# A change to a kernel

A Trainium2 kernel in raw Bass. Each change is traced through the code before it is run; then its result is given, and at the end why.

## The inputs

From the reference program:

~~~python
kernel_name = 'mk_adaln_ffn_d2_seqx_r8_e47c89'
~~~

The reference program's inputs, by name, type and shape:

~~~text
x: float32 [32, 32, 256]
itok_B_0_7: int32 [32]
fside_8xS_0: float32 [8, 32]
L0_cond_weights: float32 [8, 32, 32]
L0_ffn_gate_w: float32 [32, 256]
L0_ffn_w11: float32 [32, 128, 256]
L0_ffn_w33: float32 [32, 128, 256]
L0_ffn_w22: float32 [32, 256, 128]
L0_ffn_sw1: float32 [256, 256]
L0_ffn_sw2: float32 [256, 256]
L0_ffn_sw3: float32 [256, 256]
L1_cond_weights: float32 [8, 32, 32]
L1_ffn_w_up: float32 [512, 256]
L1_ffn_w_down: float32 [256, 512]
~~~

## The kernel

This version passes the check below. Parts that the changes do not touch are left out, as marked.

~~~python
from contextlib import ExitStack
import numpy as np
import concourse.bass as bass
from concourse import mybir
P = 128
B, S, D = 32, 32, 256
N = B * S
NT = N // P
NPAIR = NT // 2
BPT = P // S
KD = D // P
SUBJ = 8
E, INTER = 32, 128
GROUPS, TOPK_G, TOPK = 8, 4, 6
ROUTE_SCALE = 2.5
# ... lines 16 to 18 left out
XTILES = N * TOPK // P
XSTEPS = XTILES // 2
PAIRS_MAX = XTILES + E - 1
PAIRS = -(-PAIRS_MAX // 16) * 16
UNROLL = 8
XR = 4
LOOKUP = 8
YR = 3
XKEEP = 36
SPARE = 12
ROW = D + E
STEPS = PAIRS // 2
# ... lines 31 to 33 left out
ADDED = 3
# ... lines 35 to 40 left out
UP = 512
# ... lines 42 to 46 left out
F16 = mybir.dt.float16
BF16 = mybir.dt.bfloat16
I32 = mybir.dt.int32
# ... lines 50 to 63 stand in the diff
            return ctx.enter_context(nc.sbuf_tensor(name, shape, dt))
        def sem(name):
            return ctx.enter_context(nc.semaphore(name))
        ps = ctx.enter_context(nc.psum_tensor("ps", [P, 8, 512], F32))
        X = sb("X", [P, NT, D])
        cst = sb("cst", [P, C_END])
# ... lines 70 to 75 stand in the diff
        lowerb = sb("lowerb", [P, P], BF16)
        onesb = sb("onesb", [P, P], BF16)
        ones = sb("ones", [P, P])
# ... lines 79 to 107 stand in the diff
        ends = sb("ends", [P, 2, E])
        first_last = sb("first_last", [P, 2, E])
        spans = sb("spans", [P, E])
# ... lines 111 to 115 left out
        table = sb("table", [1, 3, PAIRS], I32)
# ... lines 117 to 126 left out
        W = sb("W", [P, EA, WCOLS])
# ... lines 128 to 165 left out
        q2T = wt_area[:, 0:512].bitcast(BF16).rearrange("p (t a n) -> p t a n", t=2, a=KU)
        tern = wflat[:, E * WCOLS:E * WCOLS + KD * UP].bitcast(BF16).rearrange("p (n c) -> p n c", n=2)
        amax1, m1, qs1, fsq, guard2, amax2, m2, qs2, f2 = (
# ... lines 169 to 176 stand in the diff
        sums_psum, x_ready = named("sums_psum x_ready")
        filled, cond_ready, rows_psum, rows_ready, xT_psum, xT_ready, logits_psum, scores_ready = named(
            "filled cond_ready rows_psum rows_ready xT_psum xT_ready logits_psum scores_ready")
        w_abs_ready, w_tot_psum, w_inv_ready, w_t_ready, tern_ready = named("w_abs_ready w_tot_psum w_inv_ready w_t_ready tern_ready")
        sgu, ssg, sh, sy = named("sh_gu_ready sh_sg_ready sh_h_ready sh_y_done")
        base_ready, chosen_ready, rank_psum, place_ready, pair_ready, table_psum, table_ready, tile8_ready, token_tile_ready, hot_ready, hot_used, slots_ready = named(
            "base_ready chosen_ready rank_psum place_ready pair_ready table_psum table_ready tile8_ready token_tile_ready hot_ready hot_used slots_ready")
# ... lines 184 to 187 left out
        up_psum, r_ready, r2_ready, mixed_ready, f_psum = named("up_psum r_ready r2_ready mixed_ready f_psum")
        qs2_ready, q2t_ready, q2T_psum, q2T_ready, d_psum, final_ready = named(
            "qs2_ready q2t_ready q2T_psum q2T_ready d_psum final_ready")
# ... lines 191 to 196 stand in the diff
        WCHUNK = 4
        W_FIRST = 2 * WCHUNK
        flat2 = "p t c -> p (t c)"
        xf_tiles = xf_dram.rearrange("(i p) d -> p i d", p=P)
        def pairs_in(s):
# ... lines 202 to 212 stand in the diff
                sp.dma_start(W[:, e:e + WCHUNK, :], experts[e:e + WCHUNK].rearrange("e p c -> p e c")).then_inc(w_in, 16)
            for e in range(0, W_FIRST, WCHUNK):
                load_experts(e)
            sp.wait_ge(rows_ready, NT)
# ... lines 217 to 222 stand in the diff
                sp.wait_ge(y_out[s % YR], 16 * (s // YR + 1))
                sp.sem_inc(stored, 1)
            for s in range(STEPS):
                n = pairs_in(s)
                sp.wait_ge(y_copied, s + 1)
                if s == BLANK_STEP:
                    sp.wait_ge(blank, 16 * BLANKS)
                sp.dma_start(y_rows[:, s, 0:n, :], yv[:, s % YR, 0:n * D].rearrange("p (t d) -> p t d", t=n)).then_inc(y_out[s % YR], 16)
# ... lines 231 to 236 left out
                if s == XSTEPS - 2:
                    sp.wait_ge(w_col_ready, XSTEPS)
                    sp.dma_start(up_s, w_up).then_inc(wq_in, 16)
                    sp.dma_start(down_s, w_down).then_inc(wq_in, 16)
            landed(STEPS - 1)
            for i in range(NT):
                sp.wait_ge(final_ready, i + 1)
                sp.dma_start(out[i], X[:, i, :]).then_inc(out_done, 16)
            sp.wait_ge(out_done, 16 * NT)
        @block.gpsimd
        def _(pool):
            nc.gpsimd.memset(ones[:, :], 1.0)
            nc.gpsimd.memset(onesb[:, :], 1.0)
# ... lines 250 to 259 stand in the diff
                                                 bass.IndirectOffsetOnAxis(slot_token[:, 2 * s + t:2 * s + t + 1], 0)
                                                 ).then_inc(xg_in[s % XR], 16)
            pool.wait_ge(xf_out, 16)
# ... lines 263 to 268 left out
            def fetch_rows(i, k):
                nc.gpsimd.indirect_dma_start(yg(i, k), None, y_dram,
                                             bass.IndirectOffsetOnAxis(fetch[:, i, TOPK - 1 - k:TOPK - k], 0)).then_inc(yg_in[i][k], 16)
# ... lines 272 to 294 left out
        def front(i):
            return ps[:, (0, 1, 6)[i % 3], 0:D]
        def halfbank(b):
            return ps[:, b, :].rearrange("p (t c) -> p t c", t=2)
# ... lines 299 to 310 stand in the diff
                for t in range(2):
                    for k in range(KD):
# ... lines 313 to 325 stand in the diff
                    for k in range(KD):
                        at = k * 256 + c * INTER
                        mm = T.matmul(halfbank(4 + s % 2)[:, c, :], W[:, e, at:at + INTER], xT[:, k, q * 256:(q + 1) * 256],
                                      start=(k == 0), stop=(k == KD - 1))
                mm.then_inc(sgu, 1)
            def sh_down(s):
                e, q = E + s // NPAIR, s % NPAIR
                pe.wait_ge(sh, s + 1)
                for t in range(2):
                    mm = T.matmul(halfbank(q)[:, t, :], h[:, s % 2, t, :], W[:, e, 512:512 + D],
                                  start=(e == E and t == 0), stop=(e == EA - 1), skip_group_check=True)
                mm.then_inc(sy, 1)
            def ranks():
                pe.wait_ge(chosen_ready, 1)
                T.matmul(ps[:, 7, 256:512], lowerb[:, :], chosen[:, :, :].rearrange("p i e -> p (i e)"), start=True, stop=False)
                for j in range(NT - 1):
                    mm = T.matmul(ps[:, 7, 256 + (j + 1) * E:512].rearrange("p (i e) -> p i e", e=E), onesb[:, :],
                                  chosen[:, j, :].unsqueeze(1).broadcast_to([P, NT - 1 - j, E]),
                                  start=False, stop=(j == NT - 2))
                for j in range(NT):
                    mm = T.matmul(ps[:, 7, 0:E], onesb[:, :], chosen[:, j, :], start=(j == 0), stop=(j == NT - 1))
                mm.then_inc(rank_psum, 1)
            def table_rows():
                pe.wait_ge(pair_ready, 1)
                for n in range(3):
                    mm = T.matmul(ps[0:1, 6, n * PAIRS:(n + 1) * PAIRS], pair_of[:, n:n + 1], ident[:, 0:PAIRS], start=True, stop=True)
                mm.then_inc(table_psum, 1)
            def invert(i):
                pe.wait_ge(token_tile_ready, i + 1)
                for k in range(TOPK):
                    mm = T.matmul(ps[:, 7, 0:XTILES], hot_row[:, i, :, k], token_tile[:, i, :, k],
                                  start=(i == 0 and k == 0), stop=(i == NT - 1 and k == TOPK - 1))
                mm.then_inc(hot_used, 1)
            def latest():
                pe.wait_ge(latest_ready, 1)
                T.transpose(ps[0:NT * 8, 5, 0:P], turn8[:, :, :].rearrange("p i k -> p (i k)"), ident).then_inc(late_psum, 1)
            def latest_row():
                pe.wait_ge(late_ready, 1)
                T.matmul(ps[0:1, 5, P:P + NT * 8], late[:, :], ident[0:NT * 8, 0:NT * 8], start=True, stop=True).then_inc(row_psum, 1)
            pe.wait_ge(sw_in, 16)
# ... lines 366 to 394 stand in the diff
                for t in range(2):
                    for k in range(KD):
                        at = (2 * t + k) * P
                        mm = T.transpose(ps[:, s % 2, at:at + P], xg[:, s % XR, t, k * P:(k + 1) * P], ident)
                mm.then_inc(xa_psum, 1)
            def gate_up(s, xs):
                pe.wait_ge(w_now_ready, s + 1)
                pe.wait_ge(xgT_ready, min(s + 1, XSTEPS))
                for t in range(pairs_in(s)):
                    for c in range(2):
                        for k in range(KD):
                            at = k * 256 + c * INTER
                            mm = T.matmul(halfbank(2 + s % 2)[:, t, c * P:(c + 1) * P], w_now[:, s % 2, t, at:at + INTER],
                                          xgT[:, bass.ds(xs[t], 1), k, :], start=(k == 0), stop=(k == KD - 1))
                mm.then_inc(gu_ready, 1)
            def down(s, es):
# ... lines 411 to 413 left out
                for t in range(pairs_in(s)):
                    mm = T.matmul(halfbank(6 + s % 2)[:, t, :], h[:, s % 2, t, :],
                                  W[:, bass.ds(es[t], 1), 512:512 + D], start=True, stop=True)
                mm.then_inc(y_psum, 1)
# ... lines 418 to 420 left out
            pe.wait_ge(w_in, 16 * (E // WCHUNK))
            pe.wait_ge(base_ready, NPAIR - 1)
# ... lines 423 to 425 left out
            pe.wait_ge(base_ready, NPAIR)
            for s0 in range(0, STEPS, LOOKUP):
                es = looked_up(mybir.EngineType.PE, 0, s0, s0 + LOOKUP, E - 1)
                for u in range(LOOKUP):
# ... lines 430 to 442 left out
                    if s == XSTEPS + 5:
                        pe.wait_ge(w_abs_ready, 2)
                        T.matmul(ps[:, 5, 256:258], ones[:, :], w_abs[:, :], start=True, stop=True).then_inc(w_tot_psum, 1)
            def sums(i):
                if i >= 3:
                    pe.wait_ge(q1T_ready, i - 2)
                for k in range(ADDED, TOPK):
                    pe.wait_ge(yg_in[i][k], 16)
                    mm = T.matmul(front(i), ident, yg(i, k), start=(k == ADDED), stop=(k == TOPK - 1))
                mm.then_inc(sums_psum, 1)
            def condition1(i):
                pe.wait_ge(x_ready, i + 1)
                if i == 0:
                    pe.wait_ge(cond_ready, NPAIR + NPAIR)
                for a in range(KD):
                    mm = T.matmul(front(i)[:, a * P:(a + 1) * P], X[:, i, a * P:(a + 1) * P], cond_bd[:, 1, i, :],
# ... lines 459 to 464 stand in the diff
                mm.then_inc(hd_psum, 1)
            def turn1(i):
                pe.wait_ge(q1t_ready, i + 1)
                for k in range(KD):
                    mm = T.transpose(front(i)[:, k * P:(k + 1) * P], q1t[:, i, k * P:(k + 1) * P], ident)
                mm.then_inc(q1T_psum, 1)
            def up(i):
# ... lines 472 to 476 left out
                for m in range(KU):
                    for k in range(KD):
                        mm = T.matmul(ps[:, 2 + i % 2, m * P:(m + 1) * P], tern[:, 0, k * UP + m * P:k * UP + (m + 1) * P],
                                      q1T[:, k, i * P:(i + 1) * P], start=(k == 0), stop=(k == KD - 1))
                mm.then_inc(up_psum, 1)
            def hadamard2(i):
# ... lines 483 to 485 left out
                for a in range(KU):
                    mm = T.matmul(ps[:, 4 + i % 2, a * P:(a + 1) * P], r4[i % 2][:, a, :], had, start=True, stop=True)
                mm.then_inc(f_psum, 1)
            def turn2(i):
                pe.wait_ge(q2t_ready, i + 1)
                for a in range(KU):
                    mm = T.transpose(ps[:, 4 + i % 2, a * P:(a + 1) * P], q2t[:, i % 2, a * P:(a + 1) * P], ident)
                mm.then_inc(q2T_psum, 1)
            def down2(i):
# ... lines 495 to 497 left out
                for a in range(KU):
                    mm = T.matmul(ps[:, 7, 0:D], q2T[:, i % 2, a, :], tern[:, 1, a * D:(a + 1) * D],
                                  start=(a == 0), stop=(a == KU - 1))
                mm.then_inc(d_psum, 1)
            pe.wait_ge(y_copied, STEPS)
            for j in range(NT + 4):
                for step, lag in ((down2, 4), (sums, 0), (turn2, 3), (turn1, 1), (hadamard2, 2), (condition1, 0), (up, 1), (hadamard1, 0)):
                    if 0 <= j - lag < NT:
                        step(j - lag)
# ... lines 507 to 517 stand in the diff
                A.activation(sg[:, s % 2, :, :].rearrange(flat2), halfbank(4 + s % 2)[:, 0, :], ACT.Silu).then_inc(ssg, 1)
            def scale_tile(i):
                act.wait_ge(hot_ready, i + 1)
                A.activation(token_tile[:, i, :, :], hot_tile[:, i, :, :], ACT.Copy, scale=token[:, i:i + 1]
                             ).then_inc(token_tile_ready, 1)
# ... lines 523 to 536 stand in the diff
                if s >= 2:
                    act.wait_ge(gu_ready, s - 1)
                for t in range(pairs_in(s)):
                    ins = A.copy(w_now[:, s % 2, t, :], W[:, bass.ds(es[t], 1), 0:KD * 2 * INTER].rearrange("p a c -> p (a c)"))
                ins.then_inc(w_now_ready, 1)
            def copy_in(s):
                act.wait_ge(xa_psum, s + 1)
                at = 2 * s % XKEEP
                if 2 * s == XKEEP - 2 * NT:
                    act.wait_ge(cond_ready, NPAIR + NPAIR)
                if 2 * s >= XKEEP:
                    act.wait_ge(gu_ready, (2 * s + 1 - XKEEP + E - 1) // 2 + 1)
                A.copy(xgT_area[:, at * D:(at + 2) * D], ps[:, s % 2, :]).then_inc(xgT_ready, 1)
            def silu(s):
                act.wait_ge(gu_ready, s + 1)
                n = pairs_in(s)
                A.activation(sg[:, s % 2, 0:n, :], halfbank(2 + s % 2)[:, 0:n, 0:INTER], ACT.Silu).then_inc(sg_ready, 1)
            act.wait_ge(table_ready, 1)
            es = looked_up(mybir.EngineType.Activation, 0, 0, LOOKUP, E - 1)
            act.wait_ge(w_in, 16 * (E // WCHUNK))
# ... lines 557 to 563 left out
            for s0 in range(0, STEPS, LOOKUP):
                for u in range(LOOKUP):
# ... lines 566 to 575 left out
                    if XSTEPS + 7 <= s < XSTEPS + 11:
                        n, half = divmod(s - XSTEPS - 7, 2)
                        part = w_t[:, n, half * 512:half * 512 + 512]
                        act.wait_ge(w_inv_ready, 1)
                        A.activation(part, part, ACT.Identity, bias=magic[:, :], scale=w_inv[:, n:n + 1]).then_inc(w_t_ready, 1)
            def copy_xc(i):
                act.wait_ge(xc_psum, i + 1)
                A.copy(xcT[:, :, i * P:(i + 1) * P], front(i).rearrange("p (a n) -> p a n", a=KD)).then_inc(xcT_ready, 1)
# ... lines 584 to 587 left out
            def copy_q1(i):
                act.wait_ge(q1T_psum, i + 1)
                A.activation(q1T[:, :, i * P:(i + 1) * P], front(i).rearrange("p (k n) -> p k n", k=KD), ACT.Identity,
                             bias=neg_magic[:, :]).then_inc(q1T_ready, 1)
            def squared_relu(i):
# ... lines 593 to 595 left out
                A.activation(r[i % 2], ps[:, 2 + i % 2, :].rearrange("p (m n) -> p m n", m=KU), ACT.Relu).then_inc(r_ready, 1)
                act.wait_ge(r_ready, i + 1)
                A.activation(r2[i % 2], r[i % 2], ACT.Square).then_inc(r2_ready, 1)
# ... lines 599 to 604 left out
            def copy_q2(i):
# ... lines 606 to 608 left out
                A.activation(q2T[:, i % 2, :, :], ps[:, 4 + i % 2, :].rearrange("p (a n) -> p a n", a=KU), ACT.Identity,
                             bias=neg_magic[:, :]).then_inc(q2T_ready, 1)
# ... lines 611 to 615 left out
        def _(v):
            chained = [0]
            def link(ins):
                chained[0] += 1
                ins.then_inc(dve_chain, 1)
                v.wait_ge(dve_chain, chained[0])
            V = nc.vector
            def bc(ap, dims, shape):
# ... lines 624 to 648 stand in the diff
                              ).then_inc(xT_ready, 1)
            def sh_mul(s):
                v.wait_ge(ssg, s + 1)
                V.tensor_tensor(h[:, s % 2, :, :].rearrange(flat2), sg[:, s % 2, :, :].rearrange(flat2), halfbank(4 + s % 2)[:, 1, :],
                                ALU.mult).then_inc(sh, 1)
            def base(q):
                v.wait_ge(sy, SH - NPAIR + q + 1)
                V.tensor_tensor(X[:, 2 * q:2 * q + 2, :].rearrange(flat2), ps[:, q, :], X[:, 2 * q:2 * q + 2, :].rearrange(flat2),
                                ALU.add).then_inc(base_ready, 1)
            groups = [P, NT, GROUPS, E // GROUPS]
            def grouped(t):
                return t[:, :, :].rearrange("p i (g m) -> p i g m", g=GROUPS)
            v.wait_ge(scores_ready, 1)
            link(V.tensor_reduce(gmax[:, :, 0:GROUPS], grouped(scores), AX.X, ALU.max))
            for i in range(NT):
                ins = V.max(gtop[:, i, :], gmax[:, i, 0:GROUPS])
# ... lines 665 to 687 stand in the diff
            rank = ps[:, 7, 256:512].rearrange("p (i e) -> p i e", e=E)
            link(V.tensor_tensor_scan(ends[:, 1, :], ones[:, 0:E], ps[:, 7, 0:E], 0.0, ALU.mult, ALU.add))
            link(V.scalar_tensor_tensor(base1, ends[:, 1, :], 1.0, ps[:, 7, 0:E], ALU.add, ALU.subtract))
# ... lines 691 to 697 stand in the diff
            def tile_below(out, turned, at):
                link(V.tensor_scalar(turned, at, 1.0 / P, -0.5 - 0.5 / P, ALU.mult, ALU.add))
                return V.tensor_scalar(out, turned, MAGIC, MAGIC, ALU.add, ALU.subtract)
            link(tile_below(tile8[:, :, :], turn8[:, :, :], place8[:, :, :]))
# ... lines 702 to 707 stand in the diff
                link(V.scalar_tensor_tensor(spans[:, :], last, 1.0, first, ALU.add, ALU.subtract))
                link(V.tensor_tensor_scan(pairs_end[:, :], ones[:, 0:E], spans[:, :], 0.0, ALU.mult, ALU.add))
                link(V.tensor_tensor(pairs_from[:, :], pairs_end[:, :], spans[:, :], ALU.subtract))
                link(V.tensor_tensor(shift[:, :], pairs_from[:, :], first, ALU.subtract))
                V.tensor_scalar(begun[:, 0, :], pairs_end[:, :], token[:, 0:1], None, ALU.is_le)
                link(V.scalar_tensor_tensor(begun[:, 1, :], pairs_from[:, :], token[:, 0:1], shift[:, :], ALU.is_le, ALU.mult))
                V.tensor_reduce(pair_of[:, 0:1], begun[:, 0, :], AX.X, ALU.add)
                link(V.tensor_reduce(pair_of[:, 3:4], begun[:, 1, :], AX.X, ALU.max))
                V.tensor_scalar(pair_of[:, 0:1], pair_of[:, 0:1], float(E - 1), None, ALU.min)
                link(V.tensor_scalar(pair_of[:, 3:4], pair_of[:, 3:4], -1.0, token[:, 0:1], ALU.mult, ALU.add))
                link(V.tensor_scalar(pair_of[:, 3:4], pair_of[:, 3:4], float(XTILES - 1), None, ALU.min))
                link(V.tensor_scalar(pair_of[:, 4:5], pair_of[:, 3:4], float(XKEEP), -float(XKEEP), ALU.is_ge, ALU.mult))
                V.tensor_tensor(pair_of[:, 1:2], pair_of[:, 3:4], pair_of[:, 4:5], ALU.add)
                V.scalar_tensor_tensor(pair_of[:, 2:3], pair_of[:, 3:4], float(E), pair_of[:, 0:1], ALU.mult, ALU.add).then_inc(pair_ready, 1)
            def tables():
                v.wait_ge(table_psum, 1)
                V.tensor_copy(table[:, :, :], ps[0:1, 6, 0:3 * PAIRS].rearrange("p (r j) -> p r j", r=3)).then_inc(table_ready, 1)
            def one_hot(i):
# ... lines 726 to 737 stand in the diff
                link(V.tensor_tensor(srep[:, :, :], chosen[:, :, :], bc(shift[:, :], [1], [P, NT, E]), ALU.mult))
                link(V.tensor_tensor(place[:, :, :], place[:, :, :], srep[:, :, :], ALU.add))
            def sorted_rows():
                for i in range(NT):
                    ins = V.max(place8[:, i, :], place[:, i, :])
                link(ins)
                V.tensor_scalar(fetch[:, :, :], place8[:, :, :], 1.0, None, ALU.subtract).then_inc(fetch_ready, 1)
            def latest_pairs():
                tile_below(turn8[:, :, :], turn8[:, :, :], place8[:, :, :]).then_inc(latest_ready, 1)
            def latest():
                v.wait_ge(late_psum, 1)
                V.tensor_reduce(late[:, :], ps[0:NT * 8, 5, 0:P], AX.X, ALU.max).then_inc(late_ready, 1)
            def marks():
                v.wait_ge(row_psum, 1)
                link(V.tensor_scalar(step_f[:, :, :].rearrange("p i k -> p (i k)"), ps[0:1, 5, P:P + NT * 8], 0.5, -0.25, ALU.mult, ALU.add))
                link(V.tensor_scalar(step_f[:, :, :], step_f[:, :, :], MAGIC, MAGIC - 1.0, ALU.add, ALU.subtract))
                for k in range(EARLY):
                    ins = V.tensor_scalar(mark[:, k, :], step_f[:, :, TOPK - 1 - k], 1.0, float(STEPS), ALU.max, ALU.min)
                ins.then_inc(mark_ready, 1)
            for i in range(NT):
# ... lines 758 to 770 stand in the diff
            sh_mul(7)
            base(2)
            base(3)
            def weight_sum(n):
                v.wait_ge(wq_in, 32)
                V.tensor_reduce(w_abs[:, n:n + 1], (up_s, down_s)[n], AX.X, ALU.add, apply_absolute_value=True).then_inc(w_abs_ready, 1)
            def weight_scales():
                v.wait_ge(w_tot_psum, 1)
                link(V.tensor_scalar(w_tot[:, :], ps[:, 5, 256:258], 1.0 / (UP * D), EPS, ALU.mult, ALU.max))
                V.reciprocal(w_inv[:, :], w_tot[:, :]).then_inc(w_inv_ready, 1)
                link(V.scalar_tensor_tensor(up_sq[:, :], w_tot[:, 0:1], float(D) ** -1 * float(UP) ** -0.5, w_tot[:, 0:1], ALU.mult, ALU.mult))
                link(V.reciprocal(up_guard[:, :], up_sq[:, :]))
                V.tensor_scalar(up_guard[:, :], up_guard[:, :], EPS / QMAX, None, ALU.mult)
            def ternary(b):
                n, half = divmod(b, 2)
                at = slice(half * 512, half * 512 + 512)
                v.wait_ge(w_t_ready, b + 1)
# ... lines 788 to 796 stand in the diff
            def mul(s):
                v.wait_ge(sg_ready, s + 1)
                n = pairs_in(s)
                V.tensor_tensor(h[:, s % 2, 0:n, :], sg[:, s % 2, 0:n, :], halfbank(2 + s % 2)[:, 0:n, INTER:], ALU.mult
                                ).then_inc(h_ready, 1)
            def copy_y(s, at):
# ... lines 803 to 806 left out
                for t in range(pairs_in(s)):
                    ins = V.tensor_scalar(yv[:, s % YR, t * D:(t + 1) * D], halfbank(6 + s % 2)[:, t, :],
                                          w_cols[:, bass.ds(at[t], 1)], None, ALU.mult)
                ins.then_inc(y_copied, 1)
# ... lines 811 to 813 left out
            for s0 in range(0, STEPS, LOOKUP):
                at = looked_up(mybir.EngineType.DVE, 2, s0, s0 + LOOKUP, XTILES * E - 1)
# ... lines 816 to 840 left out
            for k in range(ADDED):
                for i in range(NT):
                    v.wait_ge(yg_in[i][k], 16)
                    ins = V.tensor_tensor(X[:, i, :], X[:, i, :], yg(i, k), ALU.add)
                link(ins)
            def add(i):
                v.wait_ge(sums_psum, i + 1)
                V.tensor_tensor(X[:, i, :], front(i), X[:, i, :], ALU.add).then_inc(x_ready, 1)
            def stats1(i):
                v.wait_ge(hd_psum, i + 1)
                at = slice(i, i + 1)
                link(V.tensor_reduce(amax1[:, at], front(i), AX.X, ALU.max, apply_absolute_value=True))
                link(V.tensor_scalar(m1[:, at], amax1[:, at], EPS * float(D) ** 0.5, 1.0 / QMAX, ALU.max, ALU.mult))
                V.reciprocal(qs1[:, at], m1[:, at]).then_inc(qs1_ready, 1)
            def factors1(i):
                v.wait_ge(qs1_ready, i + 1)
                at = slice(i, i + 1)
                V.scalar_tensor_tensor(fsq[:, at], m1[:, at], up_sq[:, :], m1[:, at], ALU.mult, ALU.mult)
                V.scalar_tensor_tensor(guard2[:, at], qs1[:, at], up_guard[:, :], qs1[:, at], ALU.mult, ALU.mult)
            def mix(i):
# ... lines 861 to 867 left out
                V.tensor_tensor(c[:, 1, :, :], b[:, 0, :, :], b[:, 1, :, :], ALU.subtract).then_inc(mixed_ready, 1)
            def stats2(i):
                v.wait_ge(f_psum, i + 1)
                at = slice(i, i + 1)
                link(V.tensor_reduce(amax2[:, at], ps[:, 4 + i % 2, :], AX.X, ALU.max, apply_absolute_value=True))
                link(V.scalar_tensor_tensor(m2[:, at], amax2[:, at], 1.0 / QMAX, guard2[:, at], ALU.mult, ALU.max))
                V.reciprocal(qs2[:, at], m2[:, at]).then_inc(qs2_ready, 1)
                V.scalar_tensor_tensor(f2[:, at], m2[:, at], w_tot[:, 1:2], fsq[:, at], ALU.mult, ALU.mult)
            def final(i):
                v.wait_ge(d_psum, i + 1)
                V.scalar_tensor_tensor(X[:, i, :], ps[:, 7, 0:D], f2[:, i:i + 1], X[:, i, :], ALU.mult, ALU.add).then_inc(final_ready, 1)
# ... lines 879 to 882 left out
def hadamard(n):
    m = np.ones((1, 1), np.float32)
    while m.shape[0] < n:
        m = np.block([[m, m], [m, -m]])
    return m
def constants():
    c = np.zeros((P, C_END), np.float32)
    c[:, C_ID:C_ID + P] = np.eye(P)
    c[:, C_HAD:C_HAD + 3 * P] = np.concatenate([hadamard(P), hadamard(P), -hadamard(P)], 1)
# ... lines 892 to 897 stand in the diff
    import concourse.bacc as _bacc
    from concourse.bass_utils import run_bass_kernel_spmd as _run
# ... lines 900 to 907 stand in the diff
        return np.swapaxes(t, -3, -2)
    def expert(w1, w3, w2):
        gu = np.concatenate([inward(w1), inward(w3)], -1).reshape(-1, P, KD * 2 * INTER)
        return np.concatenate([gu, np.swapaxes(w2, -1, -2)], -1)
    sw = [a["L0_ffn_sw1"].reshape(SHARED, INTER, D), a["L0_ffn_sw3"].reshape(SHARED, INTER, D),
# ... lines 913 to 923 stand in the diff
    }
    arrays = {k: np.ascontiguousarray(v) for k, v in arrays.items()}
    nc = _bacc.Bacc("TRN2", target_bir_lowering=False, num_devices=1)
    aps = {k: nc.dram_tensor(f"in_{k}", v.shape, mybir.dt.from_np(v.dtype), kind="ExternalInput").ap() for k, v in arrays.items()}
    out = nc.dram_tensor("out_0", (NT, P, D), F32, kind="ExternalOutput").ap()
    xf_dram = nc.dram_tensor("xf_rows", (N, ROW), F32).ap()
    y_dram = nc.dram_tensor("y_rows", (P * PAIRS, D), F32).ap()
    build(nc, out=out, xf_dram=xf_dram, y_dram=y_dram, **aps)
    res = _run(nc, [{f"in_{k}": v for k, v in arrays.items()}], core_ids=[0])
    return res.results[0]["out_0"].reshape(B, S, D)
~~~

## The check

Each version is built for the chip and then run in the instruction-level simulator with its race detector on. The run must end, and the outputs must be finite and agree with the reference within bounds. A version can fail by a data race, a semaphore race, a deadlock, NaN or inf, wrong values, a read of memory that it has not written, or a refusal by the build. The simulator fills memory that was never written with NaN and refuses most reads of bytes that still belong to an earlier tile.

## Change 1, to the kernel above

~~~diff
--- before.py
+++ after.py
@@ -50,14 +50,17 @@
 ALU = mybir.AluOpType
 ACT = mybir.ActivationFunctionType
 AX = mybir.AxisListType
-C_ID = 0
-C_HAD = C_ID + P
-C_LOWER = C_HAD + 3 * P
+C_DELTA = 0
+C_OWN = C_DELTA + S
+C_DIAG = C_OWN + 2
+C_TOKEN = C_DIAG + BPT
+C_ID = C_TOKEN + NT
+C_LOWER = C_ID + P
 C_IOTA = C_LOWER + P
-C_DIAG = C_IOTA + P
-C_TOKEN = C_DIAG + BPT
-C_END = C_TOKEN + NT
-def build(nc, x, subj_rows, bias, gate, experts, cond, w_up, w_down, consts, out, xf_dram, y_dram):
+C_HAD = C_IOTA + P
+C_END = C_HAD + 3 * P
+SELS = 2 * S + 2
+def build(nc, x, subj_rows, gate, experts, cond, w_up, w_down, consts, out, xf_dram, y_dram):
     ctx = ExitStack()
     with ctx:
         def sb(name, shape, dt=F32):
@@ -70,6 +73,7 @@
         ident, had, lower = (cst[:, c:c + P] for c in (C_ID, C_HAD, C_LOWER))
         had_rows = [cst[:, C_HAD + a * P:C_HAD + (a + 2) * P] for a in range(KD)]
         iota = cst[:, C_IOTA:C_IOTA + P]
+        delta = cst[:, C_DELTA:C_DELTA + S]
         diag = cst[:, C_DIAG:C_DIAG + BPT]
         token = cst[:, C_TOKEN:C_TOKEN + NT]
         identb = sb("identb", [P, P], BF16)
@@ -79,29 +83,28 @@
         iota_k = sb("iota_k", [P, P, TOPK], F16)
         magic = sb("magic", [P, 1])
         neg_magic = sb("neg_magic", [P, 1])
-        subj = sb("subj", [P, NT], I32)
-        subj_f = sb("subj_f", [P, NT])
-        subj_mask = sb("subj_mask", [P, NT, SUBJ])
-        bias_s = sb("bias_s", [P, SUBJ])
-        bias_t = sb("bias_t", [P, NT, SUBJ])
+        subj = sb("subj", [P, B], I32)
+        subj_f = sb("subj_f", [P, B])
         bias_row = sb("bias_row", [P, NT])
-        cond_w = sb("cond_w", [P, 2, SUBJ, S])
-        cond_sel = sb("cond_sel", [P, 2, NT, S])
+        cond_w = sb("cond_w", [P, 2, SELS])
+        cond_sel = sb("cond_sel", [P, NT, S])
         cond_bd = sb("cond_bd", [P, 2, NT, P])
         gate_s = sb("gate_s", [P, KD, E])
         xgT_area = sb("xgT_area", [P, XKEEP * D])
         xgT = xgT_area[:, :].rearrange("p (t k n) -> p t k n", t=XKEEP, k=KD)
         rows_area, xT_area = (xgT_area[:, (XKEEP - n * NT) * D:(XKEEP - n * NT + NT) * D] for n in (2, 1))
+        own = xgT_area[:, 0:2 * B * S].rearrange("p (h b c) -> p h b c", h=2, b=B)
         rows = rows_area.rearrange("p (i d) -> p i d", i=NT)
         xT = xT_area.rearrange("p (k n) -> p k n", k=KD)
         scores = sb("scores", [P, NT, E])
         gmax = sb("gmax", [P, NT, 2 * GROUPS])
         gtop = sb("gtop", [P, NT, 8])
         grep = sb("grep", [P, NT, 2 * GROUPS])
-        gmask = sb("gmask", [P, NT, GROUPS])
-        smask = sb("smask", [P, NT, E])
+        smask_pad = sb("smask_pad", [P, NT, E + 8])
+        smask = smask_pad[:, :, 0:E]
         stop8 = sb("stop8", [P, NT, 8])
-        srep = sb("srep", [P, NT, E])
+        srep_pad = sb("srep_pad", [P, NT, E + 8])
+        srep = srep_pad[:, :, 0:E]
         chosen = sb("chosen", [P, NT, E], BF16)
         wsum = sb("wsum", [P, NT])
         wrec = sb("wrec", [P, NT])
@@ -169,8 +172,8 @@
             sb(n, [P, NT]) for n in "amax1 m1 qs1 fsq guard2 amax2 m2 qs2 f2".split())
         def named(names):
             return [sem(name) for name in names.split()]
-        cst_in, small_in, x_in, gate_in, wq_in, sw_in, w_in, xf_out, out_done = named(
-            "cst_in small_in x_in gate_in wq_in sw_in w_in xf_out out_done")
+        cst_in, ident_in, had_in, small_in, x_in, gate_in, wq_in, sw_in, w_in, xf_out, out_done, own_ready, sel_psum, bias_ready, sel_kept = named(
+            "cst_in ident_in had_in small_in x_in gate_in wq_in sw_in w_in xf_out out_done own_ready sel_psum bias_ready sel_kept")
         xg_in = named(" ".join(f"xg_in{u}" for u in range(XR)))
         y_out = named(" ".join(f"y_out{u}" for u in range(YR)))
         yg_in = [named(" ".join(f"yg_in{i}_{k}" for k in range(TOPK))) for i in range(NT)]
@@ -191,6 +194,7 @@
         blank, cw_ready, cw_out, latest_ready, late_psum, late_ready, row_psum, mark_ready = named(
             "blank cw_ready cw_out latest_ready late_psum late_ready row_psum mark_ready")
         stored = sem("stored")
+        cw_part, wrec_ready = named("cw_part wrec_ready")
         dve_chain = sem("dve_chain")
         block = ctx.enter_context(nc.Block())
         SH = SHARED * NPAIR
@@ -202,11 +206,10 @@
             return LAST_PAIRS if s == STEPS - 1 else 2
         @block.sync
         def _(sp):
-            sp.dma_start(cst[:, :], consts).then_inc(cst_in, 16)
             sp.dma_start(subj[:, :], subj_rows).then_inc(small_in, 16)
-            sp.dma_start(bias_s[:, :], bias).then_inc(small_in, 16)
-            sp.dma_start(cond_w[:, :, :, :], cond).then_inc(small_in, 16)
-            sp.dma_start(X[:, :, :], x).then_inc(x_in, 16)
+            sp.dma_start(cst[:, 0:C_ID], consts[:, 0:C_ID]).then_inc(cst_in, 16)
+            sp.dma_start(cond_w[:, :, :], cond).then_inc(small_in, 16)
+            sp.dma_start(cst[:, C_ID:C_HAD], consts[:, C_ID:C_HAD]).then_inc(ident_in, 16)
             sp.dma_start(gate_s[:, :, :], gate).then_inc(gate_in, 16)
             sp.dma_start(W[:, E:EA, :], experts[E:EA].rearrange("e p c -> p e c")).then_inc(sw_in, 16)
             def load_experts(e):
@@ -217,6 +220,7 @@
             sp.dma_start(xf_tiles[:, :, 0:D], rows[:, :, :]).then_inc(xf_out, 16)
             for e in range(W_FIRST, E, WCHUNK):
                 load_experts(e)
+            sp.dma_start(cst[:, C_HAD:C_END], consts[:, C_HAD:C_END]).then_inc(had_in, 16)
             y_rows = y_dram.rearrange("(s t p) d -> p s t d", p=P, t=2)
             expert_rows = experts.rearrange("e p (c d) -> (e p c) d", d=D)
             def landed(s):
@@ -250,10 +254,16 @@
             nc.gpsimd.memset(magic[:, :], MAGIC)
             nc.gpsimd.memset(neg_magic[:, :], -MAGIC)
             nc.gpsimd.memset(gmax[:, :, GROUPS:], -1.0)
-            pool.wait_ge(cst_in, 16)
+            nc.gpsimd.memset(smask_pad[:, :, E:], -9.0)
+            pool.wait_ge(ident_in, 16)
             nc.gpsimd.tensor_copy(identb[:, :], ident)
             nc.gpsimd.tensor_copy(lowerb[:, :], lower)
             nc.gpsimd.tensor_copy(iota_k[:, :, :], iota.unsqueeze(2).broadcast_to([P, P, TOPK])).then_inc(filled, 1)
+            pool.wait_ge(wrec_ready, 1)
+            nc.gpsimd.tensor_tensor(scores[:, :, :], scores[:, :, :], chosen[:, :, :], ALU.mult).then_inc(cw_part, 1)
+            pool.wait_ge(cw_part, 1)
+            nc.gpsimd.tensor_tensor(scores[:, :, :], scores[:, :, :], wrec[:, :].unsqueeze(2).broadcast_to([P, NT, E]), ALU.mult
+                                    ).then_inc(cw_ready, 1)
             def gather(s):
                 for t in range(2):
                     nc.gpsimd.indirect_dma_start(xg[:, s % XR, t, :], None, xf_dram,
@@ -299,12 +309,21 @@
         @block.tensor
         def _(pe):
             T = nc.tensor
-            pe.wait_ge(x_in, 16)
-            for i in range(NT):
+            def choose(i):
+                pe.wait_ge(own_ready, i // 4 + 1)
+                if i == 0:
+                    pe.wait_ge(small_in, 32)
+                for n in range(2):
+                    mm = T.matmul(ps[:, 6 + i // 4, i % 4 * SELS:(i % 4 + 1) * SELS], own[:, n, i * BPT:(i + 1) * BPT, :].rearrange("p b c -> p (b c)"),
+                                  cond_w[:, n, :], start=(n == 0), stop=(n == 1))
+                mm.then_inc(sel_psum, 1)
+            def condition0(i):
+                pe.wait_ge(x_in, 16 * (i // 4 + 1))
                 pe.wait_ge(cond_ready, i // 2 + 1)
                 T.matmul(halfbank(i // 2)[:, i % 2, :], cond_bd[:, 0, i, :], X[:, i, :], start=True, stop=True).then_inc(rows_psum, 1)
-            pe.wait_ge(filled, 1)
-            for q in range(NPAIR):
+            def turn_rows(q):
+                if q == 0:
+                    pe.wait_ge(ident_in, 16)
                 pe.wait_ge(rows_ready, 2 * q + 2)
                 if q >= 2:
                     pe.wait_ge(xT_ready, q - 1)
@@ -313,13 +332,33 @@
                         at = k * 256 + t * P
                         mm = T.transpose(ps[:, 4 + q % 2, at:at + P], rows[:, 2 * q + t, k * P:(k + 1) * P], ident)
                 mm.then_inc(xT_psum, 1)
-            pe.wait_ge(gate_in, 16)
+            def logits(q):
+                if q == 0:
+                    pe.wait_ge(gate_in, 16)
+                    pe.wait_ge(sel_kept, 1)
+                pe.wait_ge(xT_ready, q + 1)
+                for i in (2 * q, 2 * q + 1):
+                    for k in range(KD):
+                        mm = T.matmul(ps[:, 7, i * E:(i + 1) * E], xT[:, k, i * P:(i + 1) * P], gate_s[:, k, :],
+                                      start=(k == 0), stop=(k == KD - 1))
+                mm.then_inc(logits_psum, 1)
             for i in range(NT):
-                pe.wait_ge(xT_ready, i // 2 + 1)
-                for k in range(KD):
-                    mm = T.matmul(ps[:, 7, i * E:(i + 1) * E], xT[:, k, i * P:(i + 1) * P], gate_s[:, k, :],
-                                  start=(k == 0), stop=(k == KD - 1))
-            mm.then_inc(logits_psum, 1)
+                choose(i)
+            for i in range(4):
+                condition0(i)
+            turn_rows(0)
+            condition0(4)
+            condition0(5)
+            turn_rows(1)
+            condition0(6)
+            condition0(7)
+            logits(0)
+            turn_rows(2)
+            logits(1)
+            turn_rows(3)
+            logits(2)
+            logits(3)
+            pe.wait_ge(filled, 1)
             def sh_gate_up(s):
                 e, q = E + s // NPAIR, s % NPAIR
                 for c in range(2):
@@ -366,29 +405,27 @@
             sh_gate_up(0)
             sh_gate_up(1)
             sh_down(0)
-            ranks()
             sh_gate_up(2)
             sh_down(1)
+            ranks()
             sh_gate_up(3)
             sh_down(2)
             sh_gate_up(4)
             pe.wait_ge(place_ready, 1)
-            invert(0)
-            invert(1)
             sh_down(3)
-            invert(2)
-            invert(3)
+            for i in range(4):
+                invert(i)
             sh_gate_up(5)
             for i in range(4, NT):
                 invert(i)
             sh_down(4)
             sh_gate_up(6)
+            sh_down(5)
             table_rows()
-            sh_down(5)
             sh_gate_up(7)
+            sh_down(6)
             pe.wait_ge(table_ready, 1)
             xs = looked_up(mybir.EngineType.PE, 1, 0, LOOKUP, XKEEP - 1)
-            sh_down(6)
             sh_down(7)
             def turn_in(s):
                 pe.wait_ge(xg_in[s % XR], 32 * (s // XR + 1))
@@ -459,6 +496,8 @@
                                   start=True, stop=True)
                 mm.then_inc(xc_psum, 1)
             def hadamard1(i):
+                if i == 0:
+                    pe.wait_ge(had_in, 16)
                 pe.wait_ge(xcT_ready, i + 1)
                 for a in range(KD):
                     mm = T.matmul(front(i), xcT[:, a, i * P:(i + 1) * P], had_rows[a], start=(a == 0), stop=(a == KD - 1))
@@ -507,11 +546,15 @@
         @block.scalar
         def _(act):
             A = nc.scalar
+            for n in range(2):
+                A.dma_start(X[:, n * 4:n * 4 + 4, :], x[:, n * 4:n * 4 + 4, :]).then_inc(x_in, 16)
             for i in range(NT):
                 act.wait_ge(rows_psum, i // 2 * 2 + 2)
+                if i % 4 == 0:
+                    act.wait_ge(bias_ready, i // 4 + 1)
                 A.activation(rows[:, i, :], halfbank(i // 2)[:, i % 2, :], ACT.Identity, bias=bias_row[:, i:i + 1]
                              ).then_inc(rows_ready, 1)
-            act.wait_ge(logits_psum, 1)
+            act.wait_ge(logits_psum, NPAIR)
             A.activation(scores[:, :, :].rearrange("p i e -> p (i e)"), ps[:, 7, 0:NT * E], ACT.Sigmoid).then_inc(scores_ready, 1)
             def sh_silu(s):
                 act.wait_ge(sgu, s + 1)
@@ -523,14 +566,13 @@
             for s in range(4):
                 sh_silu(s)
             scale_tile(0)
-            scale_tile(1)
             sh_silu(4)
-            for i in range(2, NT):
+            for i in range(1, NT):
                 scale_tile(i)
-                if i == 3:
+                if i == 2:
                     act.wait_ge(cw_ready, 1)
                     A.dma_start(xf_tiles[:, :, D:ROW], scores[:, :, :]).then_inc(cw_out, 16)
-                if i == 4:
+                if i == 5:
                     sh_silu(5)
             sh_silu(6)
             def copy_w(s, es):
@@ -624,25 +666,29 @@
                 for d in dims:
                     ap = ap.unsqueeze(d)
                 return ap.broadcast_to(shape)
+            v.wait_ge(small_in, 16)
+            link(V.tensor_copy(subj_f[:, :], subj[:, :]))
             v.wait_ge(cst_in, 16)
-            v.wait_ge(small_in, 48)
-            link(V.tensor_copy(subj_f[:, :], subj[:, :]))
-            link(V.tensor_tensor(subj_mask[:, :, :], bc(subj_f[:, :], [2], [P, NT, SUBJ]), bc(iota[:, 0:SUBJ], [1], [P, NT, SUBJ]),
-                                 ALU.is_equal))
-            link(V.tensor_tensor(bias_t[:, :, :], bc(bias_s[:, :], [1], [P, NT, SUBJ]), subj_mask[:, :, :], ALU.mult))
-            V.tensor_reduce(bias_row[:, :], bias_t[:, :, :], AX.X, ALU.add)
-            def spread(area):
-                return area.rearrange("p (i n s) -> p i n s", i=NT, n=SUBJ)
-            def condition(layer, cond_t, i0, n):
-                at = slice(i0, i0 + n)
-                link(V.tensor_tensor(cond_t[:, at, :, :], bc(cond_w[:, layer, :, :], [1], [P, n, SUBJ, S]),
-                                     bc(subj_mask[:, at, :], [3], [P, n, SUBJ, S]), ALU.mult))
-                link(V.tensor_reduce(cond_sel[:, layer, at, :], cond_t[:, at, :, :].rearrange("p i n s -> p i s n"), AX.X, ALU.add))
-                V.tensor_tensor(cond_bd[:, layer, at, :].rearrange("p i (j s) -> p i j s", j=BPT),
-                                bc(cond_sel[:, layer, at, :], [2], [P, n, BPT, S]),
-                                bc(bc(diag, [1], [P, n, BPT]), [3], [P, n, BPT, S]), ALU.mult).then_inc(cond_ready, 1)
-            for i in range(0, NT, 2):
-                condition(0, spread(xgT_area[:, 0:NT * D]), i, 2)
+            for part in range(2):
+                at = slice(part * B // 2, (part + 1) * B // 2)
+                for n in range(2):
+                    ins = V.scalar_tensor_tensor(own[:, n, at, :], bc(subj_f[:, at], [2], [P, B // 2, S]), cst[:, C_OWN + n:C_OWN + n + 1],
+                                                 bc(delta, [1], [P, B // 2, S]), ALU.is_equal, ALU.mult)
+                ins.then_inc(own_ready, 1)
+            def spread(layer, sel, i0):
+                at = slice(i0, i0 + 2)
+                V.tensor_tensor(cond_bd[:, layer, at, :].rearrange("p i (j s) -> p i j s", j=BPT), bc(sel, [2], [P, 2, BPT, S]),
+                                bc(bc(diag, [1], [P, 2, BPT]), [3], [P, 2, BPT, S]), ALU.mult).then_inc(cond_ready, 1)
+            def chosen_weights(n):
+                return ps[:, 6 + n, 0:4 * SELS].rearrange("p (i c) -> p i c", i=4)
+            for n in range(2):
+                v.wait_ge(sel_psum, 4 * n + 4)
+                spread(0, chosen_weights(n)[:, 0:2, 0:S], 4 * n)
+                V.tensor_copy(bias_row[:, 4 * n:4 * n + 4], chosen_weights(n)[:, :, 2 * S]).then_inc(bias_ready, 1)
+                spread(0, chosen_weights(n)[:, 2:4, 0:S], 4 * n + 2)
+            for n in range(2):
+                ins = V.tensor_copy(cond_sel[:, 4 * n:4 * n + 4, :], chosen_weights(n)[:, :, S:2 * S])
+            ins.then_inc(sel_kept, 1)
             for q in range(NPAIR):
                 v.wait_ge(xT_psum, q + 1)
                 V.tensor_copy(xT[:, :, q * 256:(q + 1) * 256], ps[:, 4 + q % 2, :].rearrange("p (k n) -> p k n", k=KD)
@@ -665,23 +711,24 @@
             link(ins)
             link(V.memset(gtop[:, :, TOPK_G:], -1.0))
             for i in range(NT):
-                ins = V.match_replace(grep[:, i, :], gtop[:, i, :], gmax[:, i, :], -2.0)
+                ins = V.match_replace(grep[:, i, :], gtop[:, i, :], gmax[:, i, :], 4.0)
             link(ins)
-            link(V.tensor_scalar(gmask[:, :, :], grep[:, :, 0:GROUPS], 0.0, None, ALU.is_lt))
-            link(V.tensor_tensor(grouped(smask), grouped(scores), bc(gmask[:, :, :], [3], groups), ALU.mult))
-            link(V.tensor_scalar(gmask[:, :, :], gmask[:, :, :], 1.0, None, ALU.subtract))
+            link(V.scalar_tensor_tensor(smask.rearrange("p i (g m) -> p i g m", g=GROUPS), bc(grep[:, :, 0:GROUPS], [3], groups), 2.0, grouped(scores),
+                                        ALU.subtract, ALU.min))
             sh_mul(0)
-            link(V.tensor_tensor(grouped(smask), grouped(smask), bc(gmask[:, :, :], [3], groups), ALU.add))
+            v.wait_ge(filled, 1)
             for i in range(NT):
-                ins = V.max(stop8[:, i, :], smask[:, i, :])
+                ins = V.max(stop8[:, i, :], smask_pad[:, i, 0:E])
             link(ins)
-            link(V.memset(stop8[:, :, TOPK:], -1.0))
+            link(V.memset(stop8[:, :, TOPK:], -9.0))
             for i in range(NT):
-                ins = V.match_replace(srep[:, i, :], stop8[:, i, :], smask[:, i, :], -2.0)
+                ins = V.match_replace(srep_pad[:, i, :], stop8[:, i, :], smask_pad[:, i, :], 4.0)
             link(ins)
-            link(V.tensor_scalar(smask[:, :, :], smask[:, :, :], 0.0, None, ALU.is_ge))
-            V.scalar_tensor_tensor(chosen[:, :, :], srep[:, :, :], 0.0, smask[:, :, :], ALU.is_lt, ALU.mult).then_inc(chosen_ready, 1)
+            V.tensor_scalar(chosen[:, :, :], srep, 2.0, None, ALU.is_gt).then_inc(chosen_ready, 1)
             v.wait_ge(chosen_ready, 1)
+            link(V.tensor_reduce(wsum[:, :], stop8[:, :, 0:TOPK], AX.X, ALU.add))
+            link(V.reciprocal(wrec[:, :], wsum[:, :]))
+            V.tensor_scalar(wrec[:, :], wrec[:, :], ROUTE_SCALE, None, ALU.mult).then_inc(wrec_ready, 1)
             sh_mul(1)
             v.wait_ge(rank_psum, 1)
             base1 = ends[:, 0, :]
@@ -691,7 +738,6 @@
             V.tensor_tensor(place[:, :, :], rank, bc(base1, [1], [P, NT, E]), ALU.add).then_inc(place_ready, 1)
             v.wait_ge(place_ready, 1)
             link(V.tensor_tensor(place[:, :, :], place[:, :, :], chosen[:, :, :], ALU.mult))
-            sh_mul(2)
             for i in range(NT):
                 ins = V.max(place8[:, i, :], place[:, i, :])
             link(ins)
@@ -702,6 +748,7 @@
             link(V.scalar_tensor_tensor(turn8[:, :, :], tile8[:, :, :], -float(P), place8[:, :, :], ALU.mult, ALU.add))
             V.tensor_scalar(part8[:, :, :], turn8[:, :, :], 1.0, None, ALU.subtract).then_inc(tile8_ready, 1)
             v.wait_ge(tile8_ready, 1)
+            sh_mul(2)
             def pairs():
                 link(tile_below(first_last[:, :, :], first_last[:, :, :], ends[:, :, :]))
                 first, last = first_last[:, 0, :], first_last[:, 1, :]
@@ -726,12 +773,6 @@
                 V.tensor_tensor(hot_row[:, i, :, :], iota_k[:, :, :], bc(part8[:, i, 0:TOPK], [1], [P, P, TOPK]), ALU.is_equal)
                 V.tensor_tensor(hot_tile[:, i, :, :], iota_k[:, 0:XTILES, :], bc(tile8[:, i, 0:TOPK], [1], [P, XTILES, TOPK]),
                                 ALU.is_equal).then_inc(hot_ready, 1)
-            def weigh():
-                link(V.tensor_tensor(scores[:, :, :], scores[:, :, :], chosen[:, :, :], ALU.mult))
-                link(V.tensor_reduce(wsum[:, :], scores[:, :, :], AX.X, ALU.add))
-                link(V.reciprocal(wrec[:, :], wsum[:, :]))
-                V.scalar_tensor_tensor(scores[:, :, :], scores[:, :, :], ROUTE_SCALE, bc(wrec[:, :], [2], [P, NT, E]),
-                                       ALU.mult, ALU.mult).then_inc(cw_ready, 1)
             def shifted():
                 v.wait_ge(hot_used, NT)
                 link(V.tensor_scalar(shift[:, :], shift[:, :], float(P), None, ALU.mult))
@@ -758,13 +799,11 @@
                 one_hot(i)
                 if i in (1, 4):
                     sh_mul(3 + i // 4)
-                if i == 2:
-                    weigh()
             sh_mul(5)
             v.wait_ge(hot_used, NT)
             V.tensor_copy(slot_token[:, :], ps[:, 7, 0:XTILES]).then_inc(slots_ready, 1)
+            base(0)
             pairs()
-            base(0)
             sh_mul(6)
             tables()
             base(1)
@@ -788,9 +827,7 @@
                 link(V.tensor_scalar(tern[:, n, at], w_t[:, n, at], MAGIC, 1.0, ALU.subtract, ALU.min))
                 V.tensor_scalar(tern[:, n, at], tern[:, n, at], -1.0, None, ALU.max).then_inc(tern_ready, 1)
             def condition1(q):
-                if q == 0:
-                    v.wait_ge(xf_out, 16)
-                condition(1, spread(rows_area), 2 * q, 2)
+                spread(1, cond_sel[:, 2 * q:2 * q + 2, :], 2 * q)
             def keep_w(s):
                 v.wait_ge(xa_psum, s + 1)
                 V.tensor_copy(w_col[:, 2 * s:2 * s + 2, :], xg[:, s % XR, :, D:ROW]).then_inc(w_col_ready, 1)
@@ -892,6 +929,8 @@
     c[:, C_LOWER:C_LOWER + P] = np.arange(P)[:, None] < np.arange(P)
     c[:, C_IOTA:C_IOTA + P] = np.arange(P)
     c[:, C_DIAG:C_DIAG + BPT] = np.arange(P)[:, None] // S == np.arange(BPT)
+    c[:, C_DELTA:C_DELTA + S] = np.arange(P)[:, None] % S == np.arange(S)
+    c[:, C_OWN:C_OWN + 2] = np.arange(P)[:, None] // S + BPT * np.arange(2)
     c[:, C_TOKEN:C_TOKEN + NT] = np.arange(P)[:, None] + P * np.arange(NT)
     return c
 def kernel(**inputs):
@@ -900,8 +939,7 @@
     a = {k: np.asarray(v) for k, v in inputs.items()}
     subj = a["itok_B_0_7"]
     x = a["x"].reshape(NT, P, D).transpose(1, 0, 2)
-    def cond(w):
-        return np.tile(w.transpose(1, 0, 2), (BPT, 1, 1))
+    sel = np.concatenate([a["L0_cond_weights"], a["L1_cond_weights"], np.repeat(a["fside_8xS_0"][:, :, None], 2, 2)], 2)
     def inward(w):
         t = np.swapaxes(w, -1, -2)
         t = t.reshape(*t.shape[:-2], KD, P, t.shape[-1])
@@ -913,11 +951,10 @@
           a["L0_ffn_sw2"].reshape(D, SHARED, INTER).transpose(1, 0, 2)]
     arrays = {
         "x": x,
-        "subj_rows": np.repeat(subj.reshape(NT, BPT).T, S, axis=0),
-        "bias": np.tile(a["fside_8xS_0"].T, (BPT, 1)),
+        "subj_rows": np.tile(subj, (P, 1)),
         "gate": inward(a["L0_ffn_gate_w"]),
         "experts": np.concatenate([expert(a["L0_ffn_w11"], a["L0_ffn_w33"], a["L0_ffn_w22"]), expert(*sw)]),
-        "cond": np.stack([cond(a["L0_cond_weights"]), cond(a["L1_cond_weights"])], 1),
+        "cond": sel.reshape(2, P, SELS).transpose(1, 0, 2),
         "w_up": inward(a["L1_ffn_w_up"]).reshape(P, KD * UP),
         "w_down": a["L1_ffn_w_down"].T.reshape(KU, P, D).transpose(1, 0, 2).reshape(P, KU * D),
         "consts": constants(),
~~~

### Trace

1. The diff, in order.
- Constants: `cst` columns are reordered into three ranges, `0:C_ID`, `C_ID:C_HAD` and `C_HAD:C_END`. `delta`, `C_OWN` and `SELS` = 66 are new.
- Buffers: `own` lies in `xgT_area`, columns 0 to 2047. `cond_w` is [P,2,66], `cond_sel` is one layer, and `smask_pad` and `srep_pad` are padded to E+8.
- Semaphores: `ident_in`, `had_in`, `own_ready`, `sel_psum`, `bias_ready`, `sel_kept`, `cw_part`, `wrec_ready`.
- SP: `subj`, first constants, `cond_w`, ident constants; Hadamard constants later. The `x` load moves to ACT as two DMAs.
- Pool: pad memset, and two products on `scores`.
- PE: `choose` (banks 6, 7), interleaved `condition0`, `turn_rows`, `logits`; the `filled` wait moves after the logits; shared-expert order changes.
- ACT: `bias_ready`, `logits_psum` of NPAIR, new order of `scale_tile`.
- DVE: one-hot selection, padded top-k, `wrec`; `weigh` removed, `condition1` reduced.
- Host: arrays rebuilt to match.

2. Selection arithmetic. `own[p,n,b,c]` is 1 when subj[b] = p//32 + 4n and p%32 = c. Row (n,p) of `sel.reshape(2,P,SELS)` is subject 4n+p//32, row p%32. So `choose(i)` yields w[subj_b, c, :] for four b's, as the old masked sum did. Column 2S is the bias. For i = 0, 3 and 7 the columns are 0:66, 198:264 and 198:264, in banks 6, 6 and 7, which fit in 512. Values agree.

3. `own` against other tenants. `rows_area` starts at tile 20, column 5120, and `own` ends at 2048. `hot_row`, which starts at column 0 of `xgT_area`, overwrites `own` when DVE runs `one_hot`, after DVE's wait on `sel_psum` 8, which PE raises after the last `choose`. `own_ready` 1 covers b 0 to 15, which is i 0 to 3. Closed.

4. Banks 6 and 7. DVE reads bank 6 after `sel_psum` 4 while PE writes bank 7, and reads bank 7 after 8. `logits(0)` writes bank 7 only after `sel_kept`, which sits on the last DVE copy of that bank. ScalarE and VectorE queues are strict FIFO, and `sel_kept` is the increment of the last read. No collision.

5. Does the new wait on `small_in` name one DMA? SP issues `subj[:, :]` with `.then_inc(small_in, 16)`, then the first constants, then `cond_w` with `.then_inc(small_in, 16)`, with no wait between them. DVE opens with `v.wait_ge(small_in, 16)` and reads `subj`. The removed line was `v.wait_ge(small_in, 48)`, the total of the three loads then on it. Now the total is 32 and the wait is for 16. The Trainium skill's DMA page states that completion is not FIFO per issuing engine, and that two DMAs in flight on one semaphore can fill a count before the first has landed. HWDGE posts +1 per SDMA engine, so 10 from `subj` and 6 from `cond_w` meet 16. Nothing orders the second DMA's increments after this wait. The suspicion stands: different increments can meet it.

6. The same question for `x_in`. ACT runs `for n in range(2)` with `A.dma_start(X[:, n * 4:n * 4 + 4, :], ...)`, each adding 16 to `x_in`, back to back. `condition0(0)` waits `16 * (i // 4 + 1)` = 16 while both may be in flight; `condition0(4)` waits 32, the full total. So the first wait is again one that either load can feed, and tile 0 of X may be read before it lands. The `cst` loads, by contrast, have three separate semaphores, each waited on at its full 16.

7. The constants. DVE reads `delta`, `C_OWN` and `diag` after `cst_in` 16. PE reads `ident` after `ident_in`; Pool reads `lower` and `iota` after `ident_in`. `hadamard1(0)` waits `had_in`, and `hadamard2` begins later in PE order. `token` on ACT follows `hot_ready`, which follows `cst_in` through DVE. Closed.

8. The moved `filled` wait. Pool runs `nc.gpsimd.memset(gmax[:, :, GROUPS:], -1.0)`, and the first increment after it is `filled`. DVE reads all 16 columns in `V.match_replace(grep[:, i, :], gtop[:, i, :], gmax[:, i, :], 4.0)`. Formerly PE waited `filled` before the transposes, so `scores_ready` carried the order. Now PE waits for it after `logits(3)`, and DVE's own `v.wait_ge(filled, 1)` comes after `sh_mul(0)`, behind this read. DVE's earlier waits are `small_in`, `cst_in`, `sel_psum`, `xT_psum`, `scores_ready` and its own `dve_chain`, none of which follows Pool. So the pad columns are read with no order to their writer: a second fault, a data race. `smask_pad` is read after the wait and is sound.

9. Top-k values. A chosen group has `grep` 4, so min(4-2, score) = score; others give gmax-2, below zero. The top six are therefore the scores themselves, and `wsum` over `stop8[:, :, 0:TOPK]` equals the old sum. `stop8[6:]` = -9 consumes pad entries only. `chosen` is `srep` > 2. Values agree.

10. Pool's `scores` products. `wrec_ready` follows `chosen` and every DVE read of `scores`; `cw_part` separates the two products; ACT waits `cw_ready` before the DMA. All operands are in SBUF. Closed.

11. Removed `xf_out` wait in `condition1`. That routine no longer writes `rows_area`. `copy_in` does, after `xa_psum`, after `xg_in`, after the gathers, which follow `pool.wait_ge(xf_out, 16)`. Closed.

12. Deadlock. `ranks` after `sh_down(1)`: DVE does `sh_mul(1)` before waiting `rank_psum`. `sh_down(2)` needs `sh_mul(2)`, which needs `ranks` and `sh_silu(2)`, whose `sh_gate_up(2)` is issued before `ranks`. `sh_down(3)` needs `sh_mul(3)` in the one-hot loop after i = 1. ACT's `sh_silu(4)` follows `scale_tile(0)` and needs `sh_gate_up(4)`, issued before `place_ready`. `sh_silu(5)` after tile 5 needs `sh_gate_up(5)`, which needs tiles 0 to 3. `table_rows` needs `pairs`, which follows `base(0)`, needing `sy` 5, given by `sh_down(4)`. `sh_down(6)` needs `sh_mul(6)`, before `tables`. No cycle in the printed lines.

13. Weighing. Values, banks and order of progress hold. Two faults remain: early partial waits on semaphores shared by DMAs in flight (`small_in` 16 of 32, `x_in` 16 of 32), and the unordered read of the `gmax` pad. The `small_in` wait is the first thing DVE does and is ambiguous on every schedule; the `gmax` read comes after routing starts. The forecast is a semaphore race first, with the data race next in line.

Verdict before the run: it fails with a semaphore race (chance of passing: 12 in 100).

### Result

The version was refused by the build.

~~~text
AssertionError: scalar_tensor_tensor: in0 lowers to [[128, 128], [16, 8], [1, 8], [0, 4]], which has 3 free dimensions of more than one element; the compiler back end takes at most two besides the partition dimension (contiguous dimensions merge: slice or rearrange the operand so that they do, or issue one scalar_tensor_tensor per outer index) (the compiler back end: "ScalarTensorTensor instruction requires 2D or 3D inputs")
  line 968, in kernel: build(nc, out=out, xf_dram=xf_dram, y_dram=y_dram, **aps)
  line 657, in build: @block.vector
  line 716, in _: link(V.scalar_tensor_tensor(smask.rearrange("p i (g m) -> p i g m", g=GROUPS), bc(grep[:, :, 0:GROUPS], [3], groups), 2.0, grouped(scores),
~~~

## Trying a fix

The message refuses in0 of the `smask` instruction, line 716. `grep` has rows of 2 * GROUPS = 16 columns and only 8 are taken, so [16, 8] and [1, 8] cannot merge, and the broadcast adds [0, 4]: three free dimensions, where two are allowed. The change set this off by fusing the masking into `scalar_tensor_tensor`. Output and scores merge g and m. A repair needs two free dimensions at most: one instruction per i leaves [1, 8], [0, 4] and keeps the fused arithmetic. The `own` instructions already have two. The refusal came before any run, so the faults of steps 5, 6 and 8 are mended too: `cond_w` and the second `x` load get semaphores of their own, and the `filled` wait moves ahead of the first read of the `gmax` pad.

~~~diff
--- before.py
+++ after.py
@@ -195,5 +195,5 @@
             "blank cw_ready cw_out latest_ready late_psum late_ready row_psum mark_ready")
         stored = sem("stored")
-        cw_part, wrec_ready = named("cw_part wrec_ready")
+        cw_part, wrec_ready, sel_in, x_late_in = named("cw_part wrec_ready sel_in x_late_in")
         dve_chain = sem("dve_chain")
         block = ctx.enter_context(nc.Block())
@@ -209,5 +209,5 @@
             sp.dma_start(subj[:, :], subj_rows).then_inc(small_in, 16)
             sp.dma_start(cst[:, 0:C_ID], consts[:, 0:C_ID]).then_inc(cst_in, 16)
-            sp.dma_start(cond_w[:, :, :], cond).then_inc(small_in, 16)
+            sp.dma_start(cond_w[:, :, :], cond).then_inc(sel_in, 16)
             sp.dma_start(cst[:, C_ID:C_HAD], consts[:, C_ID:C_HAD]).then_inc(ident_in, 16)
             sp.dma_start(gate_s[:, :, :], gate).then_inc(gate_in, 16)
@@ -313,5 +313,5 @@
                 pe.wait_ge(own_ready, i // 4 + 1)
                 if i == 0:
-                    pe.wait_ge(small_in, 32)
+                    pe.wait_ge(sel_in, 16)
                 for n in range(2):
                     mm = T.matmul(ps[:, 6 + i // 4, i % 4 * SELS:(i % 4 + 1) * SELS], own[:, n, i * BPT:(i + 1) * BPT, :].rearrange("p b c -> p (b c)"),
@@ -319,5 +319,5 @@
                 mm.then_inc(sel_psum, 1)
             def condition0(i):
-                pe.wait_ge(x_in, 16 * (i // 4 + 1))
+                pe.wait_ge((x_in, x_late_in)[i // 4], 16)
                 pe.wait_ge(cond_ready, i // 2 + 1)
                 T.matmul(halfbank(i // 2)[:, i % 2, :], cond_bd[:, 0, i, :], X[:, i, :], start=True, stop=True).then_inc(rows_psum, 1)
@@ -548,5 +548,5 @@
             A = nc.scalar
             for n in range(2):
-                A.dma_start(X[:, n * 4:n * 4 + 4, :], x[:, n * 4:n * 4 + 4, :]).then_inc(x_in, 16)
+                A.dma_start(X[:, n * 4:n * 4 + 4, :], x[:, n * 4:n * 4 + 4, :]).then_inc((x_in, x_late_in)[n], 16)
             for i in range(NT):
                 act.wait_ge(rows_psum, i // 2 * 2 + 2)
@@ -711,11 +711,14 @@
             link(ins)
             link(V.memset(gtop[:, :, TOPK_G:], -1.0))
+            v.wait_ge(filled, 1)
             for i in range(NT):
                 ins = V.match_replace(grep[:, i, :], gtop[:, i, :], gmax[:, i, :], 4.0)
             link(ins)
-            link(V.scalar_tensor_tensor(smask.rearrange("p i (g m) -> p i g m", g=GROUPS), bc(grep[:, :, 0:GROUPS], [3], groups), 2.0, grouped(scores),
-                                        ALU.subtract, ALU.min))
+            for i in range(NT):
+                ins = V.scalar_tensor_tensor(smask_pad[:, i, 0:E].rearrange("p (g m) -> p g m", g=GROUPS),
+                                             bc(grep[:, i, 0:GROUPS], [2], [P, GROUPS, E // GROUPS]), 2.0,
+                                             scores[:, i, :].rearrange("p (g m) -> p g m", g=GROUPS), ALU.subtract, ALU.min)
+            link(ins)
             sh_mul(0)
-            v.wait_ge(filled, 1)
             for i in range(NT):
                 ins = V.max(stop8[:, i, :], smask_pad[:, i, 0:E])
~~~

Each masking instruction now has at most two free dimensions, and the last of the eight carries the link. Every wait on `small_in`, `sel_in`, `x_in` and `x_late_in` counts the whole of one load. `filled` depends only on Pool's own work and `ident_in`, so moving its wait brings no cycle. Two more semaphores are taken. The main risk is another refused operand, or a conflict in a left-out line, that the early refusal hid. Chance of passing: 75 in 100.

The patched version passed the check.

The build now accepts the masking line, and the check passes. The patch cures the fault for the check; the patched version was not run on a chip. The fusion stays, but as eight instructions in place of one, and `filled` is now awaited before the `match_replace` on `gmax` and before `sh_mul(0)`. The added semaphores and the moved wait ran only together with the split, so no run proves them alone.

## Why change 1 failed

The case turns on the limit on free dimensions, and the message is its source: `scalar_tensor_tensor` takes at most two besides the partition dimension, counted after contiguous ones merge. Before the change the half-row slice of `grep` was read without a broadcast, by the `tensor_scalar` that wrote `gmask`. The broadcast operand was that unpadded `gmask`, and the two instructions that read it with a broadcast were each a `tensor_tensor`.

On a chip. The build refuses this version, so no program exists and nothing reaches a chip.

The trace in hindsight. Step 9 fell short: it followed the values through the `scalar_tensor_tensor` ("min(4-2, score) = score") and took it for granted that the operands could be encoded. No step wrote out their steps and counts.

Step 13 forecast a semaphore race first, but a refusal by the build precedes anything that the simulator could find.

Steps 5, 6 and 8 agree with the printed code, though no run shows those faults: the failing version never reached the simulator, and the patched version has none of the three. There `sel_in` takes the `cond_w` load off `small_in`, `x_late_in` takes the second load of `x`, and `v.wait_ge(filled, 1)` stands ahead of the `gmax` read.

To carry over. When a change adds a `scalar_tensor_tensor` or alters one of its operands, write each operand as step and count, merge what is contiguous, and allow at most two free dimensions of more than one element. A broadcast of a slice of a padded tile is a case where the dimensions do not merge. Do this before tracing values or semaphores.
